# A change to a kernel

A Trainium2 kernel in Tile for eight cores. Each change is traced through the code before it is run; then its result is given, and at the end why.

## The inputs

From the reference program:

~~~python
kernel_name = 'mk_macaron_d1_jaxref_r8_d34b66'
~~~

The reference program's inputs, by name, type and shape, before any split over the cores:

~~~text
L0_attn_hidden_states: bfloat16 [1, 2048, 512]
L0_attn_Wq: bfloat16 [4096, 512]
L0_attn_Wk: bfloat16 [1024, 512]
L0_attn_Wv: bfloat16 [1024, 512]
L0_attn_Wo: bfloat16 [512, 4096]
L0_attn_Wg: bfloat16 [4096, 512]
L0_attn_Win: bfloat16 [32, 512]
L0_attn_dt_bias: bfloat16 [32]
L0_attn_A_log_bias: bfloat16 [32]
L0_attn_gnorm_w: bfloat16 [128]
L0_ffn_router_weight: bfloat16 [64, 512]
L0_ffn_router_bias: bfloat16 [64]
L0_ffn_expert_bias: bfloat16 [64, 512]
~~~

## The kernel

This version passes the check below.

~~~python
import numpy as np
import ml_dtypes
import concourse.bass as bass
import concourse.tile as tile
from concourse import mybir
BF = mybir.dt.bfloat16
F32 = mybir.dt.float32
ACT = mybir.ActivationFunctionType
ALU = mybir.AluOpType
PSUM = bass.MemoryType.PSUM
DRAM = bass.MemoryType.DRAM
GROUPS = [list(range(8))]
CORES = ("core_a", "core_b", "hbm")
P = 128
HID = 512
L = 2048
NCH = 16
NH = 4
def input_shard_spec():
    return {
        "L0_attn_Wq": (CORES, None),
        "L0_attn_Wk": (CORES, None),
        "L0_attn_Wv": (CORES, None),
        "L0_attn_Wg": (CORES, None),
        "L0_attn_Win": (CORES, None),
        "L0_attn_dt_bias": (CORES,),
        "L0_attn_A_log_bias": (CORES,),
        "L0_attn_Wo": (None, CORES),
    }
def _tables():
    inv = 1.0 / 10000.0 ** (np.arange(0, P, 2, dtype=np.float32) / P)
    ang = np.arange(L, dtype=np.float32)[None, :] * inv.astype(np.float32)[:, None]
    cos = np.concatenate([np.cos(ang), np.cos(ang)], 0)
    sin = np.concatenate([-np.sin(ang), np.sin(ang)], 0)
    idx = np.arange(P)
    b16 = lambda a: np.ascontiguousarray(a.astype(ml_dtypes.bfloat16))
    sel = np.zeros((P, 8, P), np.float32)
    for n in range(8):
        for s in range(8):
            for t in range(16):
                sel[s * 16 + t, n, n * 16 + t] = 1.0
    return dict(
        cs=b16(np.stack([cos, sin], 1)),
        ident=b16(np.eye(P)),
        ident32=np.eye(P, dtype=np.float32),
        ones=b16(np.full((P, P), 1.0 / P)),
        sel=b16(sel),
        tri=(idx[:, None] <= idx[None, :]).astype(np.float32),
        one32=np.ones((P, P), np.float32),
        mask=np.where(idx[None, :] >= idx[:, None], 0.0, -1e30).astype(np.float32),
    )
def kernel(tc: tile.TileContext, ins: dict, outs: list) -> None:
    from contextlib import ExitStack
    nc = tc.nc
    out = outs[0]
    x_d = ins["L0_attn_hidden_states"]
    with ExitStack() as es:
        const = es.enter_context(tc.tile_pool(name="const", bufs=1))
        big = es.enter_context(tc.tile_pool(name="big", bufs=1))
        work = es.enter_context(tc.tile_pool(name="work", bufs=2))
        small = es.enter_context(tc.tile_pool(name="small", bufs=4))
        psum = es.enter_context(tc.tile_pool(name="psum", bufs=1, space=PSUM))
        dram = es.enter_context(tc.tile_pool(name="dram", bufs=1, space=DRAM))
        def pst(tag, bufs, shape=(P, 512), dt=F32):
            return psum.tile(list(shape), dt, name="ps_" + tag, tag=tag, bufs=bufs)
        ET = mybir.EngineType
        es.enter_context(
            tc.manual_schedule(engines={ET.Activation, ET.PE, ET.DVE, ET.Pool, ET.SP})
        )
        nc.scalar.preload_act_table_set("natural_log_exp_and_others")
        pid = nc.sync.partition_id()
        xv = x_d.rearrange("o (a n r t) h -> (o r) a n t h", a=2, n=8, r=8, t=16)
        xb = []
        for a in range(2):
            t = big.tile([P, HID], BF, name=f"xb{a}", tag="vw", bufs=7)
            nc.sync.dma_start(
                out=t[:],
                in_=xv[bass.ds(pid, 1), a].rearrange("o n t h -> (o n) t h"),
            )
            xb.append(t)
        tab = _tables()
        def load_const(name, dt, q):
            arr = tab[name]
            d = nc.inline_tensor(arr, name=f"c_{name}")
            t = const.tile(list(arr.shape), dt, name=name)
            q.dma_start(out=t[:], in_=d[:])
            return t
        def load_in(name, shape, src, q=nc.sync):
            t = const.tile(shape, BF, name=name)
            q.dma_start(out=t[:], in_=src)
            return t
        def load_w(key, rows):
            nt = rows // P
            tag = {"Wq": "ktok", "Wg": "vtok", "Wo": "gate", "Wv": "vw", "Wk": "vw"}[key]
            t = big.tile([P, nt, HID], BF, name="raw_" + key, tag=tag, bufs={"gate": 4, "vw": 7}.get(tag, 1))
            nc.sync.dma_start(
                out=t[:], in_=ins["L0_attn_" + key].rearrange("(a p) h -> p a h", p=P)
            )
            return t
        ident = load_const("ident", BF, nc.gpsimd)
        rw = load_in("rw", [64, HID], ins["L0_ffn_router_weight"][:, :], nc.scalar)
        rbB = load_in("rbB", [P, 64], ins["L0_ffn_router_bias"][:].partition_broadcast(P))
        eb_raw = load_in("eb_raw", [64, HID], ins["L0_ffn_expert_bias"][:, :])
        eb = const.tile([64, HID], BF, name="eb")
        wv = load_w("Wv", 128)
        win = load_in("raw_Win", [NH, HID], ins["L0_attn_Win"][:, :])
        wk = load_w("Wk", 128)
        wq = load_w("Wq", 512)
        wg = load_w("Wg", 512)
        gw = load_in("gw", [P, 1], ins["L0_attn_gnorm_w"][:].unsqueeze(1))
        alog = load_in("alog", [P, NH], ins["L0_attn_A_log_bias"][:].partition_broadcast(P))
        dtb = load_in("dtb", [P, NH], ins["L0_attn_dt_bias"][:].partition_broadcast(P))
        wo = load_w("Wo", 512)
        tri = load_const("tri", F32, nc.gpsimd)
        one32 = load_const("one32", F32, nc.gpsimd)
        ident32 = load_const("ident32", F32, nc.gpsimd)
        ones = load_const("ones", BF, nc.gpsimd)
        mask = load_const("mask", F32, nc.gpsimd)
        nc.gpsimd.tensor_scalar(eb[:], eb_raw[:], 0.5, None, op0=ALU.mult)
        eps = const.tile([P, 1], F32, name="eps")
        nc.vector.memset(eps[:], 1e-5)
        sl = lambda i: slice(i * P, (i + 1) * P)
        rot = [0]
        def alt(shape=(P, 512), dt=F32):
            tags = [("y", 2), ("s", 1), ("c", 1), ("ss", 1), ("y", 2), ("o", 1)]
            t = tags[rot[0] % 6]
            rot[0] += 1
            return pst(t[0], t[1], shape, dt)
        rwT = const.tile([P, 4, 64], BF, name="rwT")
        rwT32 = const.tile([P, 4, 64], F32, name="rwT32")
        nws = const.tile([P, 64], F32, name="nws")
        id2 = const.tile([P, 64], BF, name="id2")
        neg1 = const.tile([P, P], BF, name="neg1")
        nc.vector.memset(neg1[:], -1.0)
        def w_r():
            pt = alt((P, 4, 64), BF)
            for kt in range(4):
                nc.tensor.transpose(pt[:, kt, :], rw[:, sl(kt)], ident[:64, :64])
            nc.scalar.copy(rwT[:], pt[:])
        def w_r2():
            pn = alt((P, 64))
            for kt in range(4):
                nc.tensor.matmul(
                    pn[:], neg1[:], rwT[:, kt, :], start=kt == 0, stop=kt == 3
                )
            nc.scalar.copy(nws[:], pn[:])
        def ln_stats(src, n=P):
            st = small.tile([P, 6], F32, name="st", tag="st")
            nc.vector.bn_stats(st[:n], src)
            mv = small.tile([P, 2], F32, name="mv", tag="mv")
            nc.vector.bn_aggr(mv[:n], st[:n])
            yield 0
            rs = small.tile([P, 1], F32, name="rs", tag="rs")
            nc.scalar.activation(rs[:n], mv[:n, 1:2], ACT.Ln, bias=eps[:n])
            nc.scalar.activation(rs[:n], rs[:n], ACT.Exp, scale=-0.5)
            return mv, rs
        def normed_T(src, mv, rs, dst, n=P):
            h = work.tile([P, HID], BF, name="h", tag="h")
            nc.vector.tensor_scalar(
                h[:n], src, mv[:n, 0:1], rs[:n], op0=ALU.subtract, op1=ALU.mult
            )
            yield 0
            p = pst("proj", 2, (P, 4, P), BF)
            for kt in range(4):
                nc.tensor.transpose(p[:, kt, :n], h[:n, sl(kt)], ident[:n, :n])
            nc.scalar.copy(
                dst.rearrange("p s k f -> p k s f"),
                p[:].rearrange("p k (s f) -> p k s f", s=2),
            )
        def ffn_steps(src, dst, n=P, ps=None, slow=False, pT=None, centre=False, xtag=None):
            lo = src.dtype == BF
            centre = centre or lo
            pj = ps or (lambda shape=(P, 512), dt=F32: pst("proj", 2, shape, dt))
            p = pT or (alt((P, 4, P), BF) if lo else pj((P, 4, P)))
            idt = ident if lo else ident32
            if pT is None:
                for kt in range(4):
                    nc.tensor.transpose(p[:, kt, :n], src[:, sl(kt)], idt[:n, :n])
            xT = work.tile([P, 4, P], BF if lo else F32, name="xT", tag="xT" if lo else "x2T", bufs=2 if lo else 1)
            nc.scalar.copy(xT[:, :, :n], p[:, :, :n])
            yield 0
            mv, rs = yield from ln_stats(src, n)
            if ps:
                ngm = small.tile([P, 1], F32, name="ngm", tag="ngm")
                nc.vector.tensor_scalar(ngm[:n], mv[:n, 0:1], -1.0, None, op0=ALU.mult)
                xc = work.tile([P, HID], F32, name="xc", tag="lt", bufs=1)
                nc.scalar.activation(xc[:n], src, ACT.Identity, bias=ngm[:n])
            elif centre and not lo:
                xc = work.tile([P, HID], F32, name="xc", tag="lt", bufs=1)
                nc.gpsimd.tensor_scalar(xc[:n], src, mv[:n, 0:1], None, op0=ALU.subtract)
            yield 0
            pl = (alt if lo else pj)((P, 64))
            wt = rwT if lo else rwT32
            for kt in range(4):
                nc.tensor.matmul(
                    pl[:n], xT[:, kt, :n], wt[:, kt, :], start=kt == 0, stop=kt == 3
                )
            yield 1
            lg = small.tile([P, 64], F32, name="lg", tag="lg", bufs=2)
            if lo:
                nc.vector.scalar_tensor_tensor(
                    lg[:n], nws[:n], mv[:n, 0:1], pl[:n], op0=ALU.mult, op1=ALU.add
                )
            nc.vector.scalar_tensor_tensor(
                lg[:n], lg[:n] if lo else pl[:n], rs[:n], rbB[:n], op0=ALU.mult, op1=ALU.add
            )
            m8 = small.tile([P, 8], F32, name="m8", tag="m8")
            nc.vector.max(m8[:n], lg[:n])
            nm = small.tile([P, 1], F32, name="nm", tag="nm")
            nc.vector.tensor_scalar(nm[:n], m8[:n, 0:1], -1.0, None, op0=ALU.mult)
            if slow:
                yield 0
            if lo:
                xc = work.tile([P, HID], F32, name="xc", tag=xtag, bufs=1)
                nc.vector.tensor_scalar(xc[:n], src, mv[:n, 0:1], None, op0=ALU.subtract)
            ex = small.tile([P, 64], F32, name="ex", tag="ex", bufs=2)
            z = small.tile([P, 1], F32, name="z", tag="z")
            nc.scalar.activation(ex[:n], lg[:n], ACT.Exp, bias=nm[:n], accum_out=z[:n])
            yield 1
            w = small.tile([P, 64], BF, name="w", tag="w")
            ws = small.tile([P, 1], F32, name="ws", tag="ws")
            nc.vector.scalar_tensor_tensor(
                w[:n], lg[:n], m8[:n, 7:8], ex[:n], op0=ALU.is_ge, op1=ALU.mult,
                accum_out=ws[:n],
            )
            if slow:
                yield 0
            pw = pj((64, P), BF)
            nc.tensor.transpose(pw[:, :n], w[:n], ident[:n, :n])
            s2 = small.tile([P, 1], F32, name="s2", tag="s2")
            nc.vector.reciprocal(s2[:n], z[:n])
            u = small.tile([P, 1], F32, name="u", tag="u")
            nc.vector.scalar_tensor_tensor(
                u[:n], ws[:n], s2[:n], rs[:n], op0=ALU.mult, op1=ALU.mult
            )
            yield 0
            wT = small.tile([64, P], BF, name="wT", tag="wT")
            nc.vector.tensor_copy(wT[:, :n], pw[:, :n])
            yield 0
            pm = pj()
            halves = (slice(0, 256), slice(256, HID)) if ps else (slice(0, HID),)
            for f in halves:
                nc.tensor.matmul(pm[:n, f], wT[:, :n], eb[:, f], start=True, stop=True)
            t = work.tile([P, HID], F32, name="t", tag="fft", bufs=2)
            if not (ps or centre):
                c = small.tile([P, 1], F32, name="c", tag="c")
                nc.vector.tensor_scalar(
                    c[:n], mv[:n, 0:1], u[:n], -0.5, op0=ALU.mult, op1=ALU.mult
                )
            nc.vector.tensor_scalar(u[:n], u[:n], 0.5, 1.0, op0=ALU.mult, op1=ALU.add)
            if not (ps or centre):
                nc.vector.tensor_scalar(
                    t[:n], src, u[:n], c[:n], op0=ALU.mult, op1=ALU.add
                )
            else:
                if ps:
                    yield 0
                f = halves[0]
                nc.vector.tensor_scalar(
                    t[:n, f], xc[:n, f], u[:n], mv[:n, 0:1], op0=ALU.mult, op1=ALU.add
                )
                for f in halves[1:]:
                    nc.scalar.activation(
                        t[:n, f], xc[:n, f], ACT.Identity, bias=mv[:n, 0:1], scale=u[:n]
                    )
            yield 1
            for f in halves:
                nc.vector.scalar_tensor_tensor(
                    dst[:, f], pm[:n, f], s2[:n], t[:n, f], op0=ALU.mult, op1=ALU.add
                )
        def exchange(cc, k, dst, src, pattern, repeat):
            kw = dict(repeat=pattern) if repeat else dict(rearrange=pattern)
            inc = cc.remote_dma_broadcast_einops(dst, src, remote_sem=cc.sems[k], **kw)
            cc.wait_inc(cc.sems[k], inc, acquire=[dst])
        evs = [big.tile([P, 2, 8, 4, 64], BF, name=f"ev{a}", tag=f"ev{a}") for a in range(2)]
        every = [big.tile([P, 4, 8, P], BF, name=f"hc{a}", tag=f"hc{a}") for a in range(2)]
        x1 = [big.tile([P, HID], F32, name=f"x1_{a}") for a in range(2)]
        cc1 = es.enter_context(ExitStack())
        ccg = cc1.enter_context(
            tc.collective(replica_groups=GROUPS, shared_outs=[e[:] for e in evs], sems=4)
        )
        def pre(a):
            t = x1[a]
            yield from ffn_steps(xb[a][:], t[:], xtag=("lt", "tmp")[a])
            mv, rs = yield from ln_stats(t[:])
            yield 1
            hn = work.tile([P, 2, 4, 64], BF, name="hn", tag="hn")
            yield from normed_T(t[:], mv, rs, hn[:])
            incs = [
                ccg.remote_dma_broadcast_einops(
                    evs[a][:, i],
                    hn[:, i],
                    remote_sem=ccg.sems[2 * a + i],
                    repeat="R p k f -> S p R k f",
                )
                for i in range(2)
            ]
            for i in range(2):
                ccg.wait_inc(ccg.sems[2 * a + i], incs[i], acquire=[evs[a][:, i]])
            yield 1
        def wT4(dst, srcs, scale=None):
            p = alt((P, 4, P), BF)
            for i, s in enumerate(srcs):
                nc.tensor.transpose(p[:, i, :], s, ident[:])
            if scale is None:
                nc.scalar.copy(dst, p[:])
            else:
                nc.scalar.activation(dst, p[:], ACT.Copy, scale=scale)
        wvT = const.tile([P, 4, 132], BF, name="wvT")
        wkT = const.tile([P, 4, P], BF, name="wkT")
        wgT = const.tile([P, NH, 4, P], BF, name="wgT")
        wqT = const.tile([P, NH, 4, P], BF, name="wqT")
        woT = const.tile([P, NH, HID], BF, name="woT")
        gw32 = const.tile([P, 1], F32, name="gw32")
        nA = const.tile([P, NH], F32, name="nA")
        def w_v():
            wT4(wvT[:, :, 0:P], [wv[:, 0, sl(k)] for k in range(4)])
            pw_ = alt((P, 4, NH), BF)
            for kt in range(4):
                nc.tensor.transpose(pw_[:, kt, :], win[:, sl(kt)], ident[:NH, :NH])
            nc.scalar.copy(wvT[:, :, P : P + NH], pw_[:])
        def w_k():
            wT4(wkT[:], [wk[:, 0, sl(k)] for k in range(4)])
        def w_g(h):
            wT4(wgT[:, h], [wg[:, h, sl(k)] for k in range(4)])
        def w_q(h):
            wT4(wqT[:, h], [wq[:, h, sl(k)] for k in range(4)])
        def w_o(h):
            wT4(
                woT[:, h, :].rearrange("p (a b) -> p a b", a=4),
                [wo[:, k, sl(h)] for k in range(4)],
                gw32[:],
            )
        def hcopy(a):
            for i in range(2):
                for kt in range(4):
                    nc.vector.tensor_copy(
                        every[a][:, kt, 4 * i : 4 * i + 4].rearrange(
                            "p n (r t) -> p n r t", r=8
                        ),
                        evs[a][:, i, :, kt, :].rearrange("p r (n t) -> p n r t", n=4),
                    )
        recv = [big.tile([P, 8, HID], BF, name=f"recv{a}") for a in range(2)]
        gate, qT, qe, vw, dec = {}, {}, {}, {}, {}
        ktok = big.tile([P, NCH, P], BF, name="ktok", tag="ktok")
        vtok = big.tile([P, NCH, P], BF, name="vtok", tag="vtok")
        bcol = big.tile([P, NCH, NH], F32, name="bcol")
        cdec = big.tile([P, NCH, NH], F32, name="cdec")
        wcol = big.tile([P, NCH, NH], F32, name="wcol")
        def grp(g, kt):
            return evs[g // 2][:, g % 2, :, kt, :].rearrange(
                "p r (n t) -> p n r t", n=4
            )
        zt = small.tile([P, NCH, NH], F32, name="zt", tag="zt", bufs=1)
        def v_dt(n2):
            p = alt((P, 2, 256))
            c0 = n2 * 2
            for j in range(2):
                for kt in range(4):
                    nc.tensor.matmul(
                        p[:, j, 0:132],
                        every[c0 // 8][:, kt, c0 % 8 + j, :],
                        wvT[:, kt, :],
                        start=kt == 0,
                        stop=kt == 3,
                    )
            nc.scalar.copy(vtok[:, c0 : c0 + 2, :], p[:, :, 0:P])
            nc.vector.tensor_tensor(
                zt[:, c0 : c0 + 2, :],
                p[:, :, P : P + NH],
                dtb[:].unsqueeze(1).broadcast_to([P, 2, NH]),
                op=ALU.add,
            )
        def dt_chain():
            W = NCH * NH
            s32 = lambda nm: small.tile([P, NCH, NH], F32, name=nm, tag=nm, bufs=1)
            fl = lambda t: t[:].rearrange("p a b -> p (a b)")
            na = s32("na")
            nc.vector.scalar_tensor_tensor(
                na[:], zt[:], -1.0, zt[:], op0=ALU.mult, op1=ALU.min
            )
            nc.scalar.activation(na[:], na[:], ACT.Exp)
            nc.scalar.activation(na[:], na[:], ACT.Ln, bias=1.0)
            dt = s32("dt")
            nc.vector.scalar_tensor_tensor(
                dt[:], zt[:], 0.0, na[:], op0=ALU.max, op1=ALU.add
            )
            g = s32("g")
            nc.vector.tensor_tensor(
                g[:], dt[:], nA[:].unsqueeze(1).broadcast_to([P, NCH, NH]), op=ALU.mult
            )
            nc.vector.tensor_scalar(dt[:], dt[:], 1e-18, None, op0=ALU.max)
            yield
            pg = alt((P, 2, W))
            nc.tensor.matmul(pg[:, 0, :], tri[:], fl(g), start=True, stop=True)
            nc.tensor.matmul(pg[:, 1, :], one32[:], fl(g), start=True, stop=True)
            Gc = s32("Gc")
            nc.vector.tensor_copy(fl(Gc), pg[:, 0, :])
            nc.scalar.activation(dt[:], dt[:], ACT.Ln)
            nc.scalar.activation(fl(cdec), pg[:, 1, :], ACT.Exp)
            yield
            pr = alt((W, P))
            nc.tensor.transpose(pr[:], fl(Gc), ident32[:])
            grow = small.tile([W, P], F32, name="grow", tag="grow", bufs=1)
            nc.vector.tensor_copy(grow[:], pr[:])
            erow = small.tile([W, P], BF, name="erow", tag="erow", bufs=1)
            nc.scalar.activation(erow[:], pr[:], ACT.Exp)
            nc.gpsimd.dma_start(out=gd[:], in_=grow[:])
            nc.gpsimd.dma_start(out=ed[:], in_=erow[:])
            nc.vector.tensor_tensor(bcol[:], dt[:], Gc[:], op=ALU.subtract)
            wl = s32("wl")
            nc.vector.tensor_tensor(fl(wl), pg[:, 1, :], fl(bcol), op=ALU.add)
            nc.scalar.activation(wcol[:], wl[:], ACT.Exp)
        gd = dram.tile([NCH * NH, P], F32, name="gd")
        ed = dram.tile([NCH * NH, P], BF, name="ed")
        def fetch(pair, which, store, q=nc.sync):
            if pair >= NCH // 2:
                return
            src = (gd, ed)[which]
            rs = slice(pair * 8, pair * 8 + 8)
            t = work.tile(
                [P, 8 * P], (F32, BF)[which], name=("Gb", "eGb")[which], tag=("Gb", "eGb")[which]
            )
            q.dma_start(
                out=t[:], in_=src[rs, :].rearrange("a b -> (a b)").partition_broadcast(P)
            )
            store[pair] = t[:].rearrange("p (n h i) -> p n h i", n=2, h=NH)
        def gate_mm(g, h, early=True):
            if g not in gate:
                gate[g] = big.tile([P, NH, 512], BF, name="gate", tag="gate", bufs=4)
            p = alt() if early else pst("proj", 2)
            for kt in range(4):
                nc.tensor.matmul(
                    p[:], wgT[:, h, kt, :], grp(g, kt), start=kt == 0, stop=kt == 3
                )
            sg = work.tile([P, 512], F32, name="sg", tag=("lt", "tmp")[h % 2], bufs=1)
            nc.scalar.activation(sg[:], p[:], ACT.Tanh, scale=0.5)
            return g, h, p, sg
        def gate_mul(g, h, p, sg):
            nc.vector.scalar_tensor_tensor(
                gate[g][:, h, :], sg[:], 1.0, p[:], op0=ALU.add, op1=ALU.mult
            )
        def gate_unit(g, h):
            gate_mul(*gate_mm(g, h))
        def qk_unit(g, h, early=False):
            if g not in qT:
                qT[g] = big.tile([P, NH + 1, 512], BF, name="qT", tag="qT", bufs=3)
            raw = work.tile([P, 512], BF, name="raw", tag="raw", bufs=4)
            sw = work.tile([P, 512], BF, name="sw", tag="sw", bufs=4)
            p = alt() if early else pst("proj", 2)
            for kt in range(4):
                w = wkT[:, kt, :] if h == 4 else wqT[:, h, kt, :]
                nc.tensor.matmul(p[:], w, grp(g, kt), start=kt == 0, stop=kt == 3)
            nc.scalar.copy(raw[:], p[:])
            nc.sync.dma_start(out=sw[0:64], in_=raw[64:128])
            nc.sync.dma_start(out=sw[64:128], in_=raw[0:64])
            return g, h, raw, sw
        def rope(unit):
            g, h, raw, sw = unit
            gs = slice(g * 512, (g + 1) * 512)
            nc.vector.tensor_tensor(raw[:], raw[:], cs_t[:, 0, gs], op=ALU.mult)
            nc.vector.tensor_tensor(sw[:], sw[:], cs_t[:, 1, gs], op=ALU.mult)
            nc.vector.tensor_tensor(qT[g][:, h, :], raw[:], sw[:], op=ALU.add)
        def k_transpose(g):
            p = pst("proj", 2, (P, 4, P), BF)
            for j in range(4):
                nc.tensor.transpose(p[:, j, :], qT[g][:, NH, sl(j)], ident[:])
            nc.vector.tensor_copy(ktok[:, g * 4 : g * 4 + 4, :], p[:])
        Gbs, eGbs, gms = {}, {}, {}
        def p_gm(c):
            if c >= NCH:
                return
            gm = work.tile([P, NH, P], F32, name="gm", tag="gm")
            nc.gpsimd.tensor_tensor(
                gm[:],
                Gbs[c // 2][:, c % 2],
                mask[:].unsqueeze(1).broadcast_to([P, NH, P]),
                op=ALU.add,
            )
            gms[c] = gm
        def a_dec(c):
            if c >= NCH:
                return
            gm = gms.pop(c)
            dec[c] = big.tile([P, NH, P], BF, name="dec", tag="dec", bufs=5)
            for h in range(NH):
                nc.scalar.activation(
                    dec[c][:, h, :], gm[:, h, :], ACT.Exp, bias=bcol[:, c, h : h + 1]
                )
        def p_vw(c):
            if c >= NCH - 1:
                return
            vw[c] = big.tile([P, NH, P], BF, name="vw", tag="vw", bufs=7)
            nc.gpsimd.tensor_tensor(
                vw[c][:],
                vtok[:, c, :].unsqueeze(1).broadcast_to([P, NH, P]),
                wcol[:, c, :].unsqueeze(2).broadcast_to([P, NH, P]),
                op=ALU.mult,
            )
        def p_qe(c):
            if c >= NCH:
                return
            if c > 0:
                qe[c] = big.tile([P, NH, P], BF, name="qe", tag="qe", bufs=3)
                (nc.gpsimd if c >= 13 else nc.vector).tensor_tensor(
                    qe[c][:],
                    qT[c // 4][:, 0:NH, sl(c % 4)],
                    eGbs[c // 2][:, c % 2],
                    op=ALU.mult,
                )
        state = {}
        def t_scores(c):
            if c >= NCH:
                return
            cs = sl(c % 4)
            qt = qT[c // 4]
            ps = pst("s", 1, (P, NH, P))
            nc.tensor.matmul(ps[:], qt[:, NH, cs], qt[:, 0:NH, cs], start=True, stop=True)
            state["s", c] = ps
        def v_sd(c):
            if c >= NCH:
                return
            sd = work.tile([P, NH, P], BF, name="sd", tag="sd")
            nc.vector.tensor_tensor(sd[:], state.pop(("s", c))[:], dec[c][:], op=ALU.mult)
            state["sd", c] = sd
        def t_y(c):
            py = pst("y", 2, (P, NH, P))
            nc.tensor.matmul(
                py[:], vtok[:, c, :], state.pop(("sd", c))[:], start=True, stop=c == 0
            )
            if c > 0:
                sb = state["S"]
                for h in range(NH):
                    nc.tensor.matmul(
                        py[:, h, :], sb[:, h, :], qe[c][:, h, :], start=False, stop=h == NH - 1
                    )
            state["py", c] = py
        def t_cs(c):
            if c >= NCH - 1:
                return
            pc = pst("c", 1, (P, NH, P))
            nc.tensor.matmul(pc[:], ktok[:, c, :], vw[c][:], start=True, stop=True)
            state["pc"] = pc
        def p_S(c):
            if c >= NCH - 1 or c == 0:
                return
            tmp = work.tile([P, NH, P], F32, name="tmp", tag="tmp", bufs=1)
            nc.gpsimd.tensor_tensor(
                tmp[:],
                state["S"][:],
                cdec[:, c, :].unsqueeze(2).broadcast_to([P, NH, P]),
                op=ALU.mult,
            )
            state["tmp"] = tmp
        def v_S(c):
            if c >= NCH - 1:
                return
            pc = state.pop("pc")
            sb = work.tile([P, NH, P], BF, name="sb", tag="sb")
            if c == 0:
                nc.vector.tensor_copy(sb[:], pc[:])
            else:
                nc.vector.tensor_tensor(sb[:], pc[:], state.pop("tmp")[:], op=ALU.add)
            state["S"] = sb
        def a_sq(c):
            sq = work.tile([P, NH, P], BF, name="sq", tag="sq")
            nc.scalar.activation(sq[:], state["py", c][:], ACT.Square)
            state["sq", c] = sq
        def v_yg(c):
            yg = work.tile([P, NH, P], BF, name="yg", tag="yg", bufs=3)
            nc.vector.tensor_tensor(
                yg[:], state.pop(("py", c))[:], gate[c // 4][:, :, sl(c % 4)], op=ALU.mult
            )
            state["yg", c] = yg
        def t_ss(c):
            pss = pst("ss", 1, (P, NH, P))
            nc.tensor.matmul(
                pss[:], ones[:], state.pop(("sq", c))[:], start=True, stop=True
            )
            state["ss", c] = pss
        def a_ln(c):
            lt = work.tile([P, NH, P], F32, name="lt", tag="lt", bufs=1)
            nc.scalar.activation(lt[:], state.pop(("ss", c))[:], ACT.Ln, bias=eps[:])
            state["lt", c] = lt
        def a_rr(c):
            lt = state.pop(("lt", c))
            rr = work.tile([P, NH, P], BF, name="rr", tag="rr")
            nc.scalar.activation(rr[:], lt[:], ACT.Exp, scale=-0.5)
            state["rr", c] = rr
        def v_yn(c):
            if c < 0:
                return
            yg = state["yg", c]
            nc.vector.tensor_tensor(yg[:], yg[:], state.pop(("rr", c))[:], op=ALU.mult)
        def t_o(c):
            if c < 0:
                return
            yg = state.pop(("yg", c))
            po = pst({NCH - 1: "c", NCH - 2: "s"}.get(c, "o"), 1)
            for h in range(NH):
                nc.tensor.matmul(
                    po[:], yg[:, h, :], woT[:, h, :], start=h == 0, stop=h == NH - 1
                )
            state["po", c] = po
        def a_ob(c):
            if c < 0:
                return
            if c % 2 == 0 and c < NCH - 2:
                state["o"] = work.tile([P, 2, HID], BF, name="ob", tag="ob")
            nc.scalar.copy(state["o"][:, c % 2, :], state.pop(("po", c))[:])
        def send(c, lone=False):
            if c < 0 or (c % 2 == 0 and not lone):
                return
            n = c % 8
            lo = n if lone else n - 1
            exchange(
                cc,
                c - 6 if lone else c // 2,
                recv[c // 8][:, lo : n + 1, :],
                state["o"][:, lo % 2 : n % 2 + 1, :],
                "R (S t) c f -> S (R t) c f",
                False,
            )
        ov = out.rearrange("o (a n r t) h -> (o a) n t r h", a=2, n=8, r=8, t=16)
        def finish_steps(a, n0, n1, res, k, ps=None, off=0, brk=(1, 3, 5, 7)):
            np_ = (n1 - n0) * 16
            pT = None
            if ps:
                pa = ps()
                nc.tensor.matmul(
                    pa[:np_], id2[:, off:], res, start=True, stop=False,
                    skip_group_check=True,
                )
                pT = ps((P, 4, P))
                for kt in range(4):
                    nc.tensor.matmul(
                        pT[:, kt, :np_],
                        res[:, sl(kt)],
                        id2[:, off:],
                        start=kt == 0,
                        stop=False,
                        skip_group_check=True,
                    )
                yield 0
            else:
                pa = pst("proj", 2)
            new = []
            for n in range(n0, n1):
                nc.tensor.matmul(
                    pa[:np_],
                    sel[:, n - n0, :np_],
                    recv[a][:, n, :],
                    start=n == n0 and not ps,
                    stop=n == n1 - 1,
                    skip_group_check=bool(ps),
                )
                new.append(n)
                if n not in brk:
                    continue
                if ps:
                    for m in new:
                        for kt in range(4):
                            nc.tensor.matmul(
                                pT[:, kt, :np_],
                                recv[a][:, m, sl(kt)],
                                sel[:, m - n0, :np_],
                                start=False,
                                stop=m == n1 - 1 and kt == 3,
                                skip_group_check=True,
                            )
                new = []
                yield 0
            if ps:
                x2 = pa
            else:
                x2 = work.tile([P, HID], F32, name="x2", tag="x2", bufs=2)
                nc.vector.tensor_tensor(x2[:np_], pa[:np_], res, op=ALU.add)
            yield 1
            ob = work.tile([P, HID], BF, name="fo", tag="fo", bufs=2)
            yield from ffn_steps(x2[:np_], ob[:np_], np_, ps, k == 0, pT, k == 1)
            yield 0
            for i, f in enumerate((slice(0, 256), slice(256, HID)) if ps else (slice(0, HID),)):
                exchange(
                    cc, 10 + k + i, fin[a][n0 * 16 : n1 * 16, :, f], ob[:np_, f],
                    "R p f -> S p R f", True,
                )
            yield 1
            for n in range(n0, n1):
                if (k == 0 and n in (2, 5)) or (k == 1 and n == 3):
                    yield 1
                q = (nc.sync, nc.scalar, nc.gpsimd)[0 if k == 2 or n < (2, 3)[k] else 2]
                q.dma_start(out=ov[a, n], in_=fin[a][n * 16 : (n + 1) * 16])
            yield 1
        pend = []
        def U(g, h):
            pend.append(qk_unit(g, h, True))
        def R():
            if pend:
                rope(pend.pop(0))
        gates = [(g, h) for g in range(4) for h in range(NH)]
        def ng(n=1):
            for _ in range(n):
                gate_unit(*gates.pop(0))
        def warm():
            p = pst("proj", 2)
            nc.tensor.matmul(
                p[:], ident[:], wqT[:, 0].rearrange("p a b -> p (a b)"), start=True, stop=True
            )
        G_ = dict(A=pre(0), B=pre(1))
        W_ = dict(r=w_r, n=w_r2, v=w_v, k=w_k)
        for w_ in """
            r A1 n A2 A3 A4 B1 B2 A5 B3 A6 v A7 A8 k q0 A9 Q1 B4 D D D D A10 E1 A11 A12 c B5
            q2 D D B6 B7 q3 B8 g0 g1 U4 B9 B10 g2 U0 B11 B12 h g3
        """.split():
            if w_[0] in "AB":
                next(G_[w_[0]], None)
            elif w_[0] == "q":
                w_q(int(w_[1]))
            elif w_[0] == "g":
                w_g(int(w_[1]))
            elif w_[0] == "D":
                warm()
            elif w_[0] == "U":
                U(0, int(w_[1]))
            elif w_ == "Q1":
                qp = alt((P, 4, P), BF)
                for i in range(4):
                    nc.tensor.transpose(qp[:, i, :], wq[:, 1, sl(i)], ident[:])
            elif w_ == "E1":
                nc.scalar.copy(wqT[:, 1], qp[:])
            elif w_ == "c":
                cs_t = load_const("cs", BF, nc.gpsimd)
            elif w_[0] == "h":
                hcopy(0)
            else:
                W_[w_]()
        nc.gpsimd.tensor_tensor(id2[:], ident[:, :64], ident[:, 64:], op=ALU.add)
        nc.gpsimd.tensor_scalar(nws[:], nws[:], 1.0 / HID, None, op0=ALU.mult)
        nc.gpsimd.tensor_tensor(
            rwT32[:], rwT[:], nws[:].unsqueeze(1).to_broadcast([P, 4, 64]), op=ALU.add
        )
        nc.vector.tensor_scalar(gw32[:], gw[:], 0.5, None, op0=ALU.mult)
        nc.scalar.activation(nA[:], alog[:], ACT.Exp)
        nc.vector.tensor_scalar(nA[:], nA[:], -1.0, None, op0=ALU.mult)
        cc1.close()
        for n2 in range(4):
            v_dt(n2)
        U(0, 1)
        U(0, 2)
        hcopy(1)
        R()
        for n2 in range(4, 8):
            v_dt(n2)
        sel = load_const("sel", BF, nc.sync)
        fin = [
            big.tile([P, 8, HID], BF, name=f"fin{a}", tag=f"hc{a}") for a in range(2)
        ]
        cc = es.enter_context(
            tc.collective(
                replica_groups=GROUPS,
                shared_outs=[t[:] for t in recv + fin],
                sems=14,
            )
        )
        va = dt_chain()
        next(va)
        U(0, 3)
        w_o(0)
        w_o(1)
        next(va)
        R()
        U(1, 4)
        list(va)
        w_o(2)
        w_o(3)
        R()
        U(1, 0)
        R()
        fetch(0, 0, Gbs, nc.gpsimd)
        fetch(0, 1, eGbs, nc.gpsimd)
        U(1, 1)
        R()
        U(1, 2)
        R()
        U(1, 3)
        R()
        nc.scalar.preload_act_table_set("exp_and_others")
        p_gm(0)
        p_gm(1)
        ng(1)
        ng(1)
        k_transpose(0)
        fetch(1, 0, Gbs)
        fetch(1, 1, eGbs)
        ng(1)
        R()
        ng(2)
        a_dec(0)
        ng(1)
        R()
        a_dec(1)
        ng(1)
        R()
        p_gm(2)
        p_qe(0)
        p_qe(1)
        p_gm(3)
        fetch(2, 0, Gbs)
        fetch(2, 1, eGbs)
        p_vw(0)
        p_vw(1)
        ng(1)
        R()
        k_transpose(1)
        U(2, 4)
        ng(1)
        a_dec(2)
        p_gm(4)
        p_vw(2)
        ng(2)
        a_dec(3)
        p_gm(5)
        p_vw(3)
        fetch(3, 0, Gbs)
        R()
        ng(2)
        a_dec(4)
        p_vw(4)
        p_vw(5)
        ng(3)
        t_scores(0)
        v_sd(0)
        nc.scalar.preload_act_table_set("natural_log_exp_and_others")
        U(2, 0)
        U(2, 1)
        units = [(2, 2), (2, 3)] + [(3, h) for h in (4, 0, 1, 2, 3)]
        fa = finish_steps(0, 0, 8, x1[0][:], 0)
        fa_at = {(8, 0): 1, (8, 1): 1, (9, 1): 1, (10, 0): 1, (10, 1): 1, (11, 0): 2,
                 (11, 1): 1, (12, 2): 1, (12, 0): 1, (12, 1): 1, (13, 0): 1, (13, 1): 1, (14, 0): 1,
                 }
        def fa_step(c, i):
            for _ in range(fa_at.get((c, i), 0)):
                next(fa)
        done_k = [2]
        def split_x1():
            xs = work.tile([P, 2, HID], BF, name="xs", tag="gm")
            nc.gpsimd.tensor_copy(xs[64:128, 0], x1[1][64:128])
            nc.gpsimd.tensor_tensor(
                xs[64:128, 1], x1[1][64:128], xs[64:128, 0], op=ALU.subtract
            )
            nc.sync.dma_start(out=xs[0:64, 0], in_=xs[64:128, 1])
            return xs
        for c in range(NCH - 1):
            t_y(c)
            t_scores(c + 1)
            t_cs(c)
            fa_step(c, 2)
            t_o(c - 2)
            p_S(c)
            a_sq(c)
            a_dec(c + 5)
            v_sd(c + 1)
            v_S(c)
            v_yn(c - 1)
            fa_step(c, 0)
            t_ss(c)
            a_ob(c - 2)
            a_ln(c)
            if c < NCH - 2:
                a_rr(c)
            v_yg(c)
            if pend:
                u = pend.pop(0)
                rope(u)
                if u[1] == 4:
                    done_k.append(u[0])
            if units:
                u = units.pop(0)
                pend.append(qk_unit(*u))
            if done_k and c % 4 == 2:
                k_transpose(done_k.pop(0))
            p_qe(c + 2)
            p_vw(c + 6)
            p_gm(c + 6)
            send(c - 2, c >= 14)
            if c % 2 == 0:
                if c:
                    fetch(c // 2 + 2, 1, eGbs)
                fetch(c // 2 + 4, 0, Gbs)
            fa_step(c, 1)
            if c == NCH - 6:
                xs = split_x1()
        ptags = [0]
        def palt(shape=(P, 512), dt=F32):
            t = [("s", 1), ("y", 2), ("c", 1), ("y", 2), ("ss", 1)][ptags[0] % 5]
            ptags[0] += 1
            return pst(t[0], t[1], shape, dt)
        fc = finish_steps(1, 5, 8, xs[:, 0], 2, palt, 16, (5, 6, 7))
        ops = dict(y=t_y, sq=a_sq, rr=a_rr, ss=t_ss, ln=a_ln, o=t_o, yn=v_yn, yg=v_yg)
        for w_ in """            y15 sq15 rr14 A Bi B ss15 ln15 rr15 A A B B o13 yn14 B b13 B o14 B yg15 yn15 B b14 B o15 A C1
            B b15 A B C2 B B C3 B B A C3 C4 C5 C6 C7 C8 C9 C10 B C11 C12 C13 C14 C15 B C16
        """.split():
            name = w_.rstrip("0123456789")
            n = int(w_[len(name) :] or 0)
            if w_ == "Bi":
                fb = finish_steps(1, 0, 5, x1[1][0:80], 1, brk=(1, 3, 4))
            elif name == "A":
                next(fa)
            elif name == "B":
                next(fb)
            elif name == "C":
                next(fc)
            elif name == "b":
                if n == 14:
                    state["o"] = work.tile([P, 2, HID], BF, name="ob", tag="ob")
                a_ob(n)
                send(n, True)
            else:
                ops[name](n)
        list(fb)
        list(fc)
~~~

## The check

Each version is built for the chip and then run in the instruction-level simulator with its race detector on. The run must end, and the outputs must be finite and agree with the reference within bounds. A version can fail by a data race, a semaphore race, a deadlock, NaN or inf, wrong values, a read of memory that it has not written, or a refusal by the build. The simulator fills memory that was never written with NaN and refuses most reads of bytes that still belong to an earlier tile. Tile gives a tile its slot at its first write; tiles of one tag take their slots in the order in which the code first writes them, while other ready work may be reordered; a deadlock over slots is found when the kernel is built.

## Change 1, to the kernel above

~~~diff
--- before.py
+++ after.py
@@ -706,11 +706,12 @@
             nc.tensor.matmul(
                 p[:], ident[:], wqT[:, 0].rearrange("p a b -> p (a b)"), start=True, stop=True
             )
+        held = {}
         G_ = dict(A=pre(0), B=pre(1))
         W_ = dict(r=w_r, n=w_r2, v=w_v, k=w_k)
         for w_ in """
-            r A1 n A2 A3 A4 B1 B2 A5 B3 A6 v A7 A8 k q0 A9 Q1 B4 D D D D A10 E1 A11 A12 c B5
-            q2 D D B6 B7 q3 B8 g0 g1 U4 B9 B10 g2 U0 B11 B12 h g3
+            r A1 n A2 A3 A4 B1 B2 A5 B3 A6 v A7 A8 k Q0 A9 Q1 B4 D D D A10 E0 E1 A11 A12 c B5
+            q2 D D B6 B7 q3 B8 g0 g1 B9 B10 U4 g2 U0 B11 B12 h g3
         """.split():
             if w_[0] in "AB":
                 next(G_[w_[0]], None)
@@ -722,12 +723,15 @@
                 warm()
             elif w_[0] == "U":
                 U(0, int(w_[1]))
-            elif w_ == "Q1":
+            elif w_[0] == "Q":
+                n = int(w_[1])
                 qp = alt((P, 4, P), BF)
                 for i in range(4):
-                    nc.tensor.transpose(qp[:, i, :], wq[:, 1, sl(i)], ident[:])
-            elif w_ == "E1":
-                nc.scalar.copy(wqT[:, 1], qp[:])
+                    nc.tensor.transpose(qp[:, i, :], wq[:, n, sl(i)], ident[:])
+                held[n] = qp
+            elif w_[0] == "E":
+                n = int(w_[1])
+                nc.scalar.copy(wqT[:, n], held.pop(n)[:])
             elif w_ == "c":
                 cs_t = load_const("cs", BF, nc.gpsimd)
             elif w_[0] == "h":
~~~

### Trace

1. The diff, in order.
 - Hunk 1: adds the dict `held`. In the word list, `q0` becomes `Q0`, `E0` is added before `E1`, one of the four `D` words after `B4` goes, and `U4` moves from before `B9` to after `B10`. Touches `wqT[:, 0]`, the PSUM tags that `alt` rotates over, tag `proj`, and tags `raw`, `sw` and `qT`.
 - Hunk 2: the `Q1`/`E1` branches take their index from the word. `Q<n>` transposes `wq[:, n, sl(i)]` into an `alt` tile kept in `held[n]`; `E<n>` copies `held.pop(n)` to `wqT[:, n]`. No shape or semaphore changes.

2. Word dispatch. The chain tests `w_[0] in "AB"`, then `"q"`, `"g"`, `"D"`, `"U"`, then `"Q"` and `"E"`. Case separates `q2` from `Q0`. `held` gets keys 0 and 1 from `Q0` and `Q1`, and `E0` and `E1` pop them once each. `qp` is rebound by `Q1`, but `E0` no longer uses that name. Python raises no error here.

3. Are the operands of the new `Q0` legal and written? `wq` comes from `load_w("Wq", 512)`, so its shape is [128, 4, 512]; `wq[:, 0, sl(i)]` is [128, 128] BF, and `ident[:]` is [128, 128] BF. The output `qp[:, i, :]` is a BF PSUM tile, with the transpose writing the input's dtype. This is what `w_q(0)` did through `wT4`, and the wq load is issued before the loop. `E0` is a ScalarE copy from PSUM to `wqT[:, 0]`, [P, 4, P] BF in SBUF. The operands are legal.

4. Can holding two `alt` tiles at once make a slot cycle? The rotation is `y, s, c, ss, y, o`. Calls in word order:
 - `r` index 0 (y); A1's `p` index 1 (s); `n` index 2 (c); A4's `pl` index 3 (ss); B1's `p` index 4 (y).
 - `v` takes 5 (o) and 6, which is y; `k` takes 7, s.
 - `Q0` takes 8, c; `Q1` takes 9, ss; B4's `pl` takes 10, y.
 - `q2` takes 11, o; `q3` takes 12, y; `g0` takes 13, s; `g1` takes 14, c.
 `Q0` holds c and `Q1` holds ss. The next c user is `g1`, long after `E0`, and the next ss user comes after that. B4's y slot has two buffers, and earlier y tiles are read by `r`, A/B and `v` copies that are already issued. No cycle arises. The old `q0` also took one `alt` call at that place, so later tags are unshifted until the moved `U4`.

5. Is the moved `U4` safe? `pre(1)` yields in this order: B1 after `xT`, B2 in `ln_stats`, B3 after it, B4 after `pl`, B5 after `ex`, B6 after `u`, B7 after `wT`, B8 after `t`, B9 in the second `ln_stats`, B10 after it, B11 after `h`, B12 after the send. B9 and B10 call neither `alt` nor `pst`, so moving `U4` across them leaves the tag sequence the same. `U(0, 4)` reads `wkT`, written by `k`, and `grp(0, kt)` from `evs[0]`, acquired in A12. Both precede it. `pend` still gets (0, 4), then (0, 0), in that order. `raw`, `sw` with four slots and `qT` keep their first-write order. This suspicion closes.

6. Who writes `wqT[:, 0]` before its first read? The reader is `warm`: `nc.tensor.matmul(p[:], ident[:], wqT[:, 0].rearrange("p a b -> p (a b)"), ...)`, run once per `D`. In the old list `q0` stood before all `D` words and its `wT4` both transposed and copied into `wqT[:, 0]`, so the reader had data. The new list runs:
 - `Q0`: four transposes into PSUM `c`, nothing to `wqT`.
 - `A9`, `Q1`: PSUM only, as far as `wqT` goes.
 - `B4`: router logits.
 - `D`, `D`, `D`: three matmuls reading `wqT[:, 0]`.
 - `A10`, then `E0`: the first write of `wqT[:, 0]`.

7. Could another line have written those bytes? The writers of `wqT` are `w_q(h)`, reached by `q2` and `q3` (slices 2 and 3, later in the list), and `E0`, `E1`. `tile(...)` for `wqT` in the `const` pool writes nothing, and no memset covers it. At the first `D`, no byte of the whole tile has been written under that name, and since a tile takes its slot at its first write, the tile does not even own a slot yet in the code's order.

8. Could scheduling put `E0`'s copy ahead of the `D` matmuls? Dependencies are recorded from the access history in the order of the code. The reads come first, so the later copy is ordered after them as a write after a read; no edge makes the reads wait for it. `manual_schedule` names PE and Activation among its engines, so those engines are set to follow the written order. The three matmuls therefore read 128 x 512 bf16 elements per trip that nothing has filled.

9. Does it matter that the `proj` result `p` in `warm` is never read? The product is discarded, and the next `proj` users overwrite with `start=True`, so wrong values would not flow to the output. The read itself is still of unwritten SBUF, which the check names as a failure. Simulated bytes would be NaN, but the nearest class is the unwritten read.

10. Remaining places. `E0` before `E1` writes `wqT[:, 0]` and `wqT[:, 1]`, and the first real readers, `U(0, 0)` and `U(0, 1)`, come after both. Dropping one `D` removes one discarded `proj` tile.

11. Weighing: the order `D` before `E0` is fixed by the word list, so the unwritten read occurs on every schedule. The slot, rotation and `U4` questions all closed. The forecast is a failure by a read of memory that was never written, met at the first `D`; NaN reported at that matmul, or a builder objection to an unwritten tile, is less likely.

Verdict before the run: it reads memory that it has not written, or goes out of bounds (chance of passing: 3 in 100).

### Result

The version read memory that it had not written, or went out of bounds.

~~~text
concourse.bass_interp.WorkerFailure: Worker process crashed during simulation: 1 (exit code 1), 2 (exit code 1), 3 (exit code 1), 4 (exit code 1), 5 (exit code 1), 6 (exit code 1), 7 (exit code 1), 8 (exit code 1)
Worker 1 raised RuntimeError: Attempt to read data for sbuf tensor wqT_178 (id: 42) accessed memory that's uninitialized
(The other workers' errors are in this exception's `raised`, and on stderr.)
~~~

## Trying a fix

Step 6 found this fault: the uninitialized `wqT_178` in worker 1's RuntimeError is `wqT`, whose slice 0 the three `D` words read before `E0` fills it. `warm` needs any written 512-column operand; `wkT`, filled by `k` before `Q0`, supplies one and leaves `E0` deferred.

~~~diff
--- before.py
+++ after.py
@@ -705,5 +705,5 @@
             p = pst("proj", 2)
             nc.tensor.matmul(
-                p[:], ident[:], wqT[:, 0].rearrange("p a b -> p (a b)"), start=True, stop=True
+                p[:], ident[:], wkT[:].rearrange("p a b -> p (a b)"), start=True, stop=True
             )
         held = {}
~~~

`w_k` copies all of `wkT` before the first `D`, and every `warm` call then reads written bf16 data of the same 128 by 512 shape. Nothing rewrites `wkT`, and the product is discarded. The first real reads of `wqT` follow their copies. The tile counts and the `alt` rotation are unchanged by the patch. The remaining risk is a second fault behind the first, from the held PSUM tiles or the moved `U4`, and it looks small. Chance of passing: 94 in 100.

The patched version passed the check.

The pass confirms that reading `wkT` in `warm` removes the unwritten read and that no second fault stood behind it; the patched version was not run on a chip. It cures the fault: every `D` now reads data that `k` filled. Nothing of the change is given up, and `E0` stays late. Moving `E0` before the first of the three `D` words would also mend it, with less delay of the copy.

## Why change 1 failed

The deciding rule is the check's ban on reading unwritten memory; the place comes from the code. In the first kernel, `q0` both transposed and copied before any `D`, which protected `warm()`.

On a chip (not run) the checker alone objects: `p` is never read, and the next `proj` user is a set of bf16 transposes, which the PSUM page says overwrite and never accumulate.

The trace in hindsight. Step 6 decided it, with step 7 ruling out other writers. Step 9 says "the next `proj` users overwrite with `start=True`": after the three `D` words the next `proj` tile is `normed_T`'s in `A12`, written by `nc.tensor.transpose` calls that pass no `start` themselves; such bf16 transposes overwrite all the same. Its conclusion that the product is discarded holds.

Step 8's claim that `manual_schedule` makes the named engines follow written order rests on the name, since its body is not printed; the recorded read-before-write order suffices. Step 11 left NaN or a builder objection open as less likely, and the message settles that as an uninitialized read. The patched version keeps the held tiles and the moved `U4` and passes, which agrees with steps 4 and 5.

To carry over. When a change splits a fused transpose-and-copy and delays the copy, list every reader of the destination between the two halves, including warm-up matmuls whose result is thrown away.
